# Two-layer metaformer forward pass with neighbourhood attention, expert mixing and masked steps

A Trainium2 kernel in raw Bass, and a series of changes to it. Each change is traced through the code, then its result is given.

The kernel keeps the whole batch in SBUF as `T` = 2 tiles of 128 partitions and runs two metaformer layers, followed by a run-time `While` loop over the unmasked attention and feed-forward steps. TensorE does centring, variances, projections and scatters into the eight banks of `PS`; ScalarE does squares, `Ln`, `Exp`, Gelu and most PSUM evacuation; VectorE and GpSimd do products, maxima and reciprocals, and the sync queue moves most of the data. Each `layernorm` centres with a matmul, squares on ScalarE, averages on TensorE, forms `rstd` as `Exp` of -0.5 times `Ln`, spreads it with `widen`, and multiplies on VectorE. Order between engines comes only from explicit semaphores with absolute counts, such as `var_rdy` and `rstd_rdy`, which rise by one per layernorm, as does `log_rdy`, which orders ScalarE's own `Ln` and `Exp`. Several instructions on one engine often share the increment attached to the last of them, as the `eps6` and `eps5` memsets share `eps_set`.

## The inputs

The reference program's inputs, by name, type and shape:

~~~text
x: float32 [8, 32, 24, 24]
L0_conv_W_trans: float32 [96, 32]
L0_ffn_gate_w: float32 [16, 32]
L0_ffn_gate_b: float32 [16]
L0_ffn_weight1: float32 [16, 33, 128]
L0_ffn_weight2: float32 [16, 129, 32]
L1_conv_Wconv: float32 [32, 32]
L1_conv_bconv: float32 [32]
L1_conv_Wa: float32 [81, 81]
L1_conv_ba: float32 [81]
L1_conv_Wb: float32 [81, 81]
L1_conv_bb: float32 [81]
L1_conv_Wc: float32 [81, 81]
L1_conv_bc: float32 [81]
L1_ffn_ffn_w1: float32 [33, 19, 32, 128]
L1_ffn_ffn_b1: float32 [33, 19, 128]
L1_ffn_ffn_w2: float32 [33, 19, 128, 32]
L1_ffn_ffn_b2: float32 [33, 19, 32]
L1_ffn_wq: float32 [33, 19, 32, 32]
L1_ffn_wk: float32 [33, 19, 32, 32]
L1_ffn_wv: float32 [33, 19, 32, 32]
L1_ffn_wo: float32 [33, 19, 32, 32]
L1_ffn_attn_mask: bool [33, 19]
L1_ffn_ffn_mask: bool [33, 19]
~~~

## The kernel

This version passes the check below. Parts that the changes do not touch are left out, as marked.

~~~python
from contextlib import ExitStack
import concourse.bass as bass
import numpy as np
from concourse import mybir
B, C, HH, WW = 8, 32, 24, 24
S = HH * WW
P = 128
TB = P // C
T = B // TB
HS = S // 2
HEADS, HD, NBR = 4, C // 4, 9
PW = WW + 2
QS = S // 4
TRI = 3
E_, H1, K_ = 16, 128, 8
SC_, NCH = 96, S // 96
FULL, TAIL = S // P, S % P
R, NP = 9, 3
R2, NPT = R * R, NP * NP
RV = HH // NP
V2 = RV * RV
BAND = NP * V2
GRP = P // NPT
NGRP = -(-B * C // GRP)
GW = GRP * NPT
ALL = NGRP - 1
END = B * C - ALL * GRP
GW_END = END * NPT
GV, GV_END = GW + V2, GW_END + V2
NB_, NOPS = 33, 19
MWORDS = -(-NB_ * NOPS // 4)
NONE = 4 * 1000
INV = 1.0 / R
_COLS = [("idn", P), ("cen", P), ("mean", T * 32), ("heads", T * P), ("hsum", T * 32), ("own", B), ("blk", GV), ("blk_end", GV_END),
         ("ebias", P), ("istep", NB_)]
OFF, _o = {}, 0
for _n, _w in _COLS:
    OFF[_n] = (_o, _o + _w)
    _o += _w
NCST = _o
def constant_table():
    t = np.zeros((P, NCST), np.float32)
    p = np.arange(P)
    def put(name, a):
        t[:a.shape[0], OFF[name][0]:OFF[name][0] + a.shape[1]] = a
    same = (p[:, None] // C == p[None, :] // C).astype(np.float32)
    put("idn", np.eye(P, dtype=np.float32))
    put("cen", np.eye(P, dtype=np.float32) - same / C)
    bg = p // HD
    for t_ in range(T):
        a = np.zeros((P, 32), np.float32)
        for g in range(HEADS):
            a[p, (t_ * TB + p // C) * HEADS + g] = np.float32(1 / C)
        t[:, OFF["mean"][0] + 32 * t_:OFF["mean"][0] + 32 * (t_ + 1)] = a
        a = np.zeros((P, 32), np.float32)
        a[p, t_ * TB * HEADS + bg] = 1
        t[:, OFF["hsum"][0] + 32 * t_:OFF["hsum"][0] + 32 * (t_ + 1)] = a
        b = np.zeros((P, P), np.float32)
        for q in range(4):
            b[32 * q + t_ * TB * HEADS + bg, p] = 1
        t[:, OFF["heads"][0] + P * t_:OFF["heads"][0] + P * (t_ + 1)] = b
    put("own", (p[:, None] % B == np.arange(B)).astype(np.float32))
    g = np.arange(GW)
    put("blk", np.concatenate([(g[:, None] % GRP == g[None, :] % GRP).astype(np.float32) * np.float32(INV),
                               np.ones((GW, V2), np.float32)], 1))
    put("blk_end", np.concatenate([(g[:GW_END, None] % END == g[None, :GW_END] % END).astype(np.float32) * np.float32(INV),
                                   np.ones((GW_END, V2), np.float32)], 1))
    e = np.arange(E_)
    put("ebias", (e[:, None] == p[None, :] // B).astype(np.float32))
    put("istep", 4 * NOPS * np.arange(NB_, dtype=np.float32)[None, :])
    return t
def row_table():
    return 4 * np.arange(NB_ * NOPS, dtype=np.float32)[None, :]
def metaformer(nc, x, L0_conv_W_trans, L0_ffn_gate_w, L0_ffn_gate_b, L0_ffn_weight1, L0_ffn_weight2,
               L1_conv_Wconv, L1_conv_bconv, L1_conv_Wa, L1_conv_ba, L1_conv_Wb, L1_conv_bb, L1_conv_Wc,
               L1_conv_bc, L1_ffn_ffn_w1, L1_ffn_ffn_b1, L1_ffn_ffn_w2, L1_ffn_ffn_b2, L1_ffn_wq, L1_ffn_wk,
               L1_ffn_wv, L1_ffn_wo, L1_ffn_attn_mask, L1_ffn_ffn_mask, consts, row_codes, out):
    f32, i32, u32, u8 = mybir.dt.float32, mybir.dt.int32, mybir.dt.uint32, mybir.dt.uint8
    ALU, ACT, AX = mybir.AluOpType, mybir.ActivationFunctionType, mybir.AxisListType
    ctx = ExitStack()
    with ctx:
        def sb(name, shape, dt=f32):
            return ctx.enter_context(nc.sbuf_tensor(name, shape, dt))
        def sem(name):
            return ctx.enter_context(nc.semaphore(name))
        cst = sb("cst", [P, NCST])
        def con(name, rows=P, first=0):
            return cst[first:first + rows, OFF[name][0]:OFF[name][1]]
        idn = con("idn")
        prods = sb("prods", [P, T, NBR + 1, S])
        x_in = prods[:, :, NBR, :]
        xs = [None] + [sb(f"x{i}", [P, T, S]) for i in (1, 2, 3)]
        sq = sb("sq", [P, T, S])
        xc = sb("xc", [P, T, S])
        vlog = sb("vlog", [P, QS])
        rstd = sb("rstd", [P, QS])
        y = sb("y", [P, T, S])
        q_sb = sb("q_sb", [P, T, S])
        kpad = sb("kpad", [P, T, HH + 2, PW])
        vpad = sb("vpad", [P, T, HH + 2, PW])
        w_nat = sb("w_nat", [96, C])
        gw_nat = sb("gw_nat", [E_, C])
        wc_nat = sb("wc_nat", [C, C])
        qkv_bd = sb("qkv_bd", [P, 3, P])
        gate_bd = sb("gate_bd", [P, T, P])
        conv_bd = sb("conv_bd", [P, P])
        att = sb("att", [P, NBR, QS])
        attn = sb("attn", [P, NBR, QS])
        smax2 = sb("smax2", [P, 2, QS])
        smax = sb("smax", [P, QS])
        srec = sb("srec", [P, QS])
        gb = sb("gb", [P, 1])
        logit = sb("logit", [P, S])
# ... lines 114 to 145 left out
        fw1 = sb("fw1", [P, H1])
        fw2 = sb("fw2", [H1, C])
        fb1 = sb("fb1", [H1, 1])
        fb2 = sb("fb2", [P, 1])
        fb2_row = sb("fb2_row", [1, C])
        one = sb("one", [1, 1])
        tok_h = sb("tok_h", [H1, 1])
        token = sb("token", [1, C])
        relu_h = prods[:, 0, 0:B, :]
        eps5 = sb("eps5", [P, 1])
        eps6 = sb("eps6", [P, 1])
        mask32 = sb("mask32", [1, 2, MWORDS], i32)
        mask8 = mask32[:, :, :].bitcast(u8)
        maskf = sb("maskf", [1, 2, NB_ * NOPS])
        both = sb("both", [1, NB_ * NOPS])
        anyf = sb("anyf", [1, NB_ * NOPS])
        rowc = sb("rowc", [1, NB_ * NOPS])
        code = sb("code", [1, NB_, NOPS])
        rmax = sb("rmax", [1, 8])
# ... lines 165 to 183 left out
        aw = sb("aw", [C, 4, C])
        PS = ctx.enter_context(nc.psum_tensor("PS", [P, 8, 512], f32))
        x_ld = [sem(f"x_ld{i}") for i in range(3)]
        c0_in, c1_in, c2_in, gb_ld, w_ld, wconv_ld, ew_ld, mask_ld, out_st = (
            sem(n) for n in ("c0_in", "c1_in", "c2_in", "gb_ld", "w_ld", "wconv_ld", "ew_ld", "mask_ld", "out_st"))
        border0, sq_set, eps_set, bd_zero, xT_ones, code_st = (
            sem(n) for n in ("border0", "sq_set", "eps_set", "bd_zero", "xT_ones", "code_st"))
        wT_done, wT_copied, mab_done, mab_copied = (
            sem(n) for n in ("wT_done", "wT_copied", "mab_done", "mab_copied"))
        xc_rdy, xc_copied, sq_rdy, var_rdy, log_rdy, rstd_rdy, rwide_rdy, y_rdy = (
            sem(n) for n in ("xc_rdy", "xc_copied", "sq_rdy", "var_rdy", "log_rdy", "rstd_rdy", "rwide_rdy", "y_rdy"))
        qkv_done, qkv_rdy, prod_rdy, gprod_rdy, score_rdy, smax_rdy, sdiff_rdy, sexp_rdy, ssum_rdy = (
            sem(n) for n in ("qkv_done", "qkv_rdy", "prod_rdy", "gprod_rdy", "score_rdy", "smax_rdy", "sdiff_rdy", "sexp_rdy",
                             "ssum_rdy"))
        srec_rdy, norm_dve, norm_pool, spread_rdy, tap_rdy, padd_rdy, vadd_rdy = (
            sem(n) for n in ("srec_rdy", "norm_dve", "norm_pool", "spread_rdy", "tap_rdy", "padd_rdy", "vadd_rdy"))
        x1_part, x1_half, x1_rdy, x2_rdy, x3_rdy = (
            sem(n) for n in ("x1_part", "x1_half", "x1_rdy", "x2_rdy", "x3_rdy"))
        logit_done, logit_rdy, yT_done, yT_rdy, top_rdy, ntop_rdy, rest_rdy, share_rdy, prob_rdy, prec_rdy = (
            sem(n) for n in ("logit_done", "logit_rdy", "yT_done", "yT_rdy", "top_rdy", "ntop_rdy", "rest_rdy",
                             "share_rdy", "prob_rdy", "prec_rdy"))
        pick_rdy, pickT_done, pickT_rdy, pool_done, pool_dve, pool_act, hid_done, hid_rdy = (
            sem(n) for n in ("pick_rdy", "pickT_done", "pickT_rdy", "pool_done", "pool_dve", "pool_act", "hid_done",
                             "hid_rdy"))
        eo_done, eobd_rdy, scat_done, ewc_sum, ewc_rdy, scat_copied = (
            sem(n) for n in ("eo_done", "eobd_rdy", "scat_done", "ewc_sum", "ewc_rdy", "scat_copied"))
        pT_done, xT_rdy, u_done, u_rdy, gram_done, gram_rdy, cval_rdy, yv_done, yv_rdy, back_done = (
            sem(n) for n in ("pT_done", "xT_rdy", "u_done", "u_rdy", "gram_done", "gram_rdy", "cval_rdy", "yv_done",
                             "yv_rdy", "back_done"))
        late_rdy, next_rdy, h_upd, row_done, ctl_step, ctrl_rdy, fw_ld, aw_ld = (
            sem(n) for n in ("late_rdy", "next_rdy", "h_upd", "row_done", "ctl_step", "ctrl_rdy", "fw_ld", "aw_ld"))
        fw1_ld, fb1_ld, fb2_ld, x3b_rdy, fw_free, z_done, fin_rdy = (
            sem(n) for n in ("fw1_ld", "fb1_ld", "fb2_ld", "x3b_rdy", "fw_free", "z_done", "fin_rdy"))
        f1_done, relu_act, relu_dve, tok1_done, tok_relu, tok_done, tok_rdy, pool_steps = (
            sem(n) for n in ("f1_done", "relu_act", "relu_dve", "tok1_done", "tok_relu", "tok_done", "tok_rdy",
                             "pool_steps"))
        wc_rep = sem("wc_rep")
        tail_rdy, bc_ld, bc_set = (sem(n) for n in ("tail_rdy", "bc_ld", "bc_set"))
        row2_done, row2_rdy, row3_rdy = (sem(n) for n in ("row2_done", "row2_rdy", "row3_rdy"))
        waited, wide_first = sem("waited"), sem("wide_first")
        at_pe, at_dve, at_act = (sem(n) for n in ("at_pe", "at_dve", "at_act"))
        def half(t, first=0, step=2):
            return PS[:, first + step * t:first + step * t + 2, 0:HS]
        def quarters(a, t):
            return a[:, t, 0:S].rearrange("p (q s) -> p q s", q=4)
        def wide(i, t):
            if i == 3:
                return PS[:, VB[i] + 2 * t:VB[i] + 2 * t + 2, 0:HS].rearrange("p b (q s) -> p b q s", q=2)
            return PS[:, VB[i]:VB[i] + 4, t * QS:(t + 1) * QS]
        def wide_out(i, t, q):
            if i == 3:
                return PS[:, VB[i] + 2 * t + q // 2, (q % 2) * QS:(q % 2 + 1) * QS]
            return PS[:, VB[i] + q, t * QS:(t + 1) * QS]
        def wide_of(i, a, t):
            if i == 3:
                return a[:, t, 0:S].rearrange("p (b q s) -> p b q s", b=2, q=2)
            return quarters(a, t)
        def band_of(t, q):
            return cst[32 * q:32 * q + 32, OFF["heads"][0] + P * t:OFF["heads"][0] + P * (t + 1)]
        XB, VB = ((0, 2), (2, 0), (0, 6), (0, 2)), (4, 4, 2, 4)
        def cut(a, t):
            return a[:, t, 0:S].rearrange("p (g s) -> p g s", g=2)
        def patches(a, i):
            return a.rearrange("p (r i c j) -> p i j r c", r=RV, i=NP, c=RV)[:, i, :, :, :]
        def band(first, i):
            return PS[:, first + i // 2, (i % 2) * BAND:(i % 2 + 1) * BAND].rearrange("p (j r c) -> p j r c", j=NP, r=RV)
        def piece(i, t, g):
            return PS[:, XB[i][t] + g, 0:HS], slice(g * HS, (g + 1) * HS)
        def rows_of(a, i):
            return a.rearrange("p q (r i c j) -> p i q r c j", r=2, i=NP, c=RV)[:, i, :, :, :, :]
        def rows24(a):
            return a.rearrange("p g (r c) -> p g r c", c=WW)
        def inner(a, t):
            return a[:, t, 1:1 + HH, 1:1 + WW].rearrange("p (g r) c -> p g r c", g=2)
        QKV = [(0, 0, 0), (1, 0, 2), (0, 1, 4), (1, 1, 6), (2, 0, 0), (2, 1, 4)]
        Q_BANK = 0
        SCORE = (2, 3, 6)
        WT, WG = HS, HS + 96
        RING = ((0, 1), (4, 5), (6, 7))
        SUM_BANK = 7
        NDVE = 6
        GROUPS = T * NBR // TRI
        def ring(p):
            return RING[p % len(RING)]
        def taps(a, t, q, dy):
            v = a[:, t, 6 * q + dy:6 * q + dy + 6, 0:WW]
            return bass.AP(v.tensor, v.offset, [v.ap[0], [1, TRI], [PW, 6], [1, WW]])
        QUADS = [(g, min(4, NGRP - g)) for g in range(0, NGRP, 4)]
        GRAM_BANK = [2, 4, 6, 2, 4]
        YV_BANK = [0, 1, 6, 7, 2]
        BACK_BANK = [0, 4]
        MAB_BANK = [6, 7, 5, 0, 1]
        PICK_BANK = (7, 2)
        PROB_BANK = 2
        HID_BANK, EOUT_BANK = 4, 5
        SLOT = (0, 4)
        Z_BANK = (0, 6)
        WIDE_ORDER = ([(t, q) for t in range(T) for q in range(4)],
                      [(0, 0), (0, 2), (1, 1), (1, 3), (0, 1), (0, 3), (1, 0), (1, 2)])
        TOK = (4, 0)
        NHALF = 2 * T
        PAIRS = -(-NPT // 2)
        APE_I, ADVE_I, AACT_I = 3, 7, 1
        APE_B, ADVE_B, AACT_B = 2 + NCH * APE_I, 3 + NCH * ADVE_I, NCH * AACT_I
        FW_DMAS = 16 * 2
        ADVE_R = 1 + B * ADVE_B
        def pool_src(j, e):
            a = PS[j * C:(j + 1) * C, 3, e * B + j:e * B + j + 1]
            return bass.AP(a.tensor, a.offset, [a.ap[0], [TB * B, TB], [P + TB, T]])
        def pool_dst(j, e):
            a = pool_bd[e * C:(e + 1) * C, :, :].rearrange("c g (e t b) -> c e b g t", e=TB, t=T)
            return a[:, e, j, :, :]
        def gate_cols(j):
            a = gate_bd[j * C:(j + 1) * C, 0, j:j + 1]
            return bass.AP(a.tensor, a.offset, [a.ap[0], [P + TB, T], [B, E_]])
        def hid_cells():
            a = hid_x[:, 0, 0:B]
            return bass.AP(a.tensor, a.offset, [a.ap[0], [TB * 32, TB], [32 + B, TB], [1, B]])
        def flat2(a):
            return a.rearrange("p (g s) -> p g s", g=2)
        x_sem = (None, x1_rdy, x2_rdy, x3_rdy)
        y_sem = (y_rdy, y_rdy, y_rdy, h_upd)
        def pair(i):
            return min(2, NPT - 2 * i)
        def runs(a, i):
            return a[:, 0:ALL * GW].rearrange("k (g q) -> k g q", q=GW)[:, :, 2 * i * GRP:(2 * i + pair(i)) * GRP]
        def u_runs(i):
            return uT[:, 0:ALL * GV].rearrange("k (g q) -> k g q", q=GV)[:, :, 2 * i * GRP:(2 * i + pair(i)) * GRP]
        def gram_cells(k, n):
            return PS[0:GW, GRAM_BANK[k]:GRAM_BANK[k] + n // 2, 0:2 * GV].rearrange("p b (g c) -> p b g c", g=2)
        def by_patch(a, i):
            return a[:, 0:ALL * GW].rearrange("k (g p j) -> k p g j", g=ALL, p=NPT)[:, 2 * i:2 * i + pair(i), :, :]
        def gw_of(g):
            return GW if g < NGRP - 1 else GW_END
        def wait_for(eng, signal, value):
            eng.wait_ge(signal, value)
            if not isinstance(value, int):
                eng.sem_inc(waited, 1)
        def band_add(vec, t, i):
            px = slice(i * BAND, (i + 1) * BAND)
            return vec.tensor_tensor(patches(y[:, t, :], i), xs[3][:, t, px].rearrange("p (j r c) -> p j r c", j=NP, r=RV),
                                     h[:, t, px].rearrange("p (j r c) -> p j r c", j=NP, r=RV), ALU.add)
        def final_add(vec, t):
            for i in range(NP):
                last = band_add(vec, t, i)
            last.then_inc(fin_rdy, 1)
        block = ctx.enter_context(nc.Block())
        @block.sync
        def _(sp):
            for g in range(2):
                sp.dma_start(cut(x_in, 0)[:, g, :], x[0:TB].rearrange("b c h w -> (b c) (h w)")[:, g * HS:(g + 1) * HS]).then_inc(x_ld[g], 16)
            sp.dma_start(w_nat[:, :], L0_conv_W_trans).then_inc(w_ld, 16)
            sp.dma_start(gw_nat[:, :], L0_ffn_gate_w).then_inc(w_ld, 16)
            sp.dma_start(wc_nat[:, :], L1_conv_Wconv).then_inc(w_ld, 16)
            sp.dma_start(cst[:, OFF["mean"][0]:OFF["hsum"][0]], consts[:, OFF["mean"][0]:OFF["hsum"][0]]).then_inc(c1_in, 16)
            sp.dma_start(cst[:, OFF["hsum"][0]:], consts[:, OFF["hsum"][0]:]).then_inc(c2_in, 16)
            sp.dma_start(gb[:, :], L0_ffn_gate_b.rearrange("(e o) -> e o", o=1).to_broadcast([E_, B]).unsqueeze(2)).then_inc(gb_ld, 16)
            sp.dma_start(mask32[0:1, 0, :], L1_ffn_attn_mask).then_inc(mask_ld, 16)
            sp.dma_start(mask32[0:1, 1, :], L1_ffn_ffn_mask).then_inc(mask_ld, 16)
            sp.dma_start(rowc[:, :], row_codes).then_inc(mask_ld, 16)
            for i, (w, b) in enumerate(((L1_conv_Wa, L1_conv_ba), (L1_conv_Wb, L1_conv_bb), (L1_conv_Wc, L1_conv_bc))):
                dst = (wa, wb, wc)[i]
                sp.dma_start(dst[:, 0:V2].rearrange("o (r c) -> o r c", r=RV),
                             w.rearrange("o (r c) -> o r c", r=R)[:, 0:RV, 0:RV]).then_inc(wconv_ld, 16)
                sp.dma_start(dst[:, V2:V2 + 1], b.rearrange("(p o) -> p o", o=1)).then_inc(wconv_ld, 16)
            sp.dma_start(bc_all[:, :], L1_conv_bconv.partition_broadcast(P)).then_inc(bc_ld, 16)
            for e in range(TB):
                sp.dma_start(ew1[e * C:(e + 1) * C, :, :],
                             L0_ffn_weight1[e::TB, 0:C, :].rearrange("g c h -> c g h")).then_inc(ew_ld, 16)
            sp.dma_start(eb1[:, :], L0_ffn_weight1[:, C, :]).then_inc(ew_ld, 16)
            sp.dma_start(ew2[:, :, 0, :], L0_ffn_weight2[:, 0:H1, :].rearrange("e h c -> h e c")).then_inc(ew_ld, 16)
            sp.dma_start(eb2[:, 0, :], L0_ffn_weight2[:, H1, :]).then_inc(ew_ld, 16)
            steps, cr, row_no = (sp.alloc_register(n) for n in ("sp_steps", "sp_code", "sp_row"))
            sp.reg_mov(steps, 0)
            sp.wait_ge(border0, 1)
            sp.wait_ge(ctrl_rdy, 1)
            sp.reg_load(cr, ctrl[0:1, 0:1])
            with sp.While(lambda: sp.snap(cr) < NONE):
                c_ = sp.snap(cr, min_val=0, max_val=4 * NB_ * NOPS - 1)
                sp.reg_mov(row_no, c_ >> 2)
                rw = sp.snap(row_no, min_val=0, max_val=NB_ * NOPS - 1)
                def of_step(w):
                    if len(w.shape) == 4:
                        return w.rearrange("b o c d -> (b o) c d")[bass.ds(rw, 1), :, :].rearrange("o c d -> (o c) d")
                    return w.rearrange("b o c -> (b o) c")[bass.ds(rw, 1), :].rearrange("o c -> c o")
                with sp.If((c_ & 2) > 0):
                    for i, w in enumerate((L1_ffn_wq, L1_ffn_wk, L1_ffn_wv, L1_ffn_wo)):
                        sp.dma_start(aw[:, i, :], of_step(w)).then_inc(aw_ld, 16)
                with sp.If((c_ & 1) > 0):
                    wait_for(sp, fw_free, sp.snap(steps, min_val=0, max_val=NB_) + 1)
                    sp.dma_start(fw1[:, :],
                                 of_step(L1_ffn_ffn_w1).unsqueeze(0).to_broadcast([TB, C, H1])).then_inc(fw1_ld, 16)
                    sp.dma_start(fb1[:, :], of_step(L1_ffn_ffn_b1)).then_inc(fb1_ld, 16)
                    sp.dma_start(fw2[:, :], of_step(L1_ffn_ffn_w2)).then_inc(fw_ld, 16)
                    sp.dma_start(fb2_row[:, :], of_step(L1_ffn_ffn_b2).rearrange("c o -> o c")).then_inc(fw_ld, 16)
                    sp.dma_start(fb2[:, :], of_step(L1_ffn_ffn_b2).unsqueeze(0).to_broadcast([TB, C, 1])).then_inc(fb2_ld, 16)
                sp.reg_add(steps, steps, 1)
                wait_for(sp, ctrl_rdy, sp.snap(steps) + 1)
                sp.reg_load(cr, ctrl[0:1, 0:1])
            done = T * sp.snap(steps, min_val=0, max_val=NB_)
            for t in range(T):
                wait_for(sp, fin_rdy, done + t + 1)
                sp.dma_start(out[t * TB:(t + 1) * TB].rearrange("b c h w -> (b c) (h w)"), y[:, t, :]).then_inc(out_st, 16)
            sp.wait_ge(out_st, 16 * T)
        @block.gpsimd
        def _(pool):
            nc.gpsimd.memset(sq[:, 0, 0:HS], 0.0).then_inc(sq_set, 1)
            nc.gpsimd.memset(eps6[:, :], 1e-6)
            nc.gpsimd.memset(eps5[:, :], 1e-5).then_inc(eps_set, 1)
            nc.gpsimd.memset(qkv_bd[:, :, :], 0.0)
            nc.gpsimd.memset(gate_bd[:, :, :], 0.0)
            nc.gpsimd.memset(conv_bd[:, :], 0.0).then_inc(bd_zero, 1)
            nc.gpsimd.memset(kpad[:, :, :, :], 0.0)
            nc.gpsimd.memset(pool_bd[:, :, :], 0.0)
            nc.gpsimd.memset(hid_x[:, :, :], 0.0)
            nc.gpsimd.memset(one[:, :], 1.0)
            nc.gpsimd.memset(late[:, :], 0.0)
            nc.gpsimd.memset(vpad[:, :, :, :], 0.0).then_inc(border0, 1)
# ... lines 402 to 417 left out
            for m in (1, 2):
                ns = slice(m * TRI, (m + 1) * TRI)
                nc.gpsimd.tensor_tensor(attn[:, ns, :], att[:, ns, :], srec[:, :].unsqueeze(1).to_broadcast([P, TRI, QS]),
                                        ALU.mult).then_inc(norm_pool, 1)
            def tap(n):
                return prods[:, n // NBR, n % NBR, :]
            def into(a, b):
                return nc.gpsimd.tensor_tensor(tap(a), tap(a), tap(b), ALU.add).then_inc(padd_rdy, 1)
# ... lines 426 to 477 left out
            pool.wait_ge(code_st, 5)
            nc.gpsimd.tensor_scalar(bits, bits, -float(NONE), None, ALU.add).then_inc(code_st, 1)
            pool.wait_ge(code_st, 6)
            nc.gpsimd.tensor_tensor(bits, bits, anyf[:, :], ALU.mult).then_inc(code_st, 1)
            pool.wait_ge(code_st, 7)
            nc.gpsimd.tensor_scalar(bits, bits, float(NONE), None, ALU.add).then_inc(code_st, 1)
            for t in range(T):
                pool.wait_ge(h_upd, t + 1)
# ... lines 486 to 488 left out
        def _(pe):
            def keep_clock(n, bank, width=HS):
                for i in range(n):
                    nc.tensor.matmul(PS[:, bank, 0:width], sq[:, 0, 0:P], sq[:, 0, 0:width], start=True, stop=True)
            def centre(i, src, t):
                for g in range(2):
                    pe.wait_ge(*((x_ld[(g, 2)[t]], 16) if i == 0 else (x_sem[i], t + 1)))
                    nc.tensor.matmul(PS[:, XB[i][t] + g, 0:HS], con("cen"), cut(src, t)[:, g, :],
                                     start=True, stop=True).then_inc(xc_rdy, 1)
            def variances(i):
                mean = con("mean").rearrange("p (t m) -> p t m", t=T)
                for t in range(T):
                    for q in range(4):
                        if q % 2 == 0:
                            pe.wait_ge(sq_rdy, 2 * (T * i + t) + q // 2 + 1)
                        last = nc.tensor.matmul(PS[32 * q:32 * q + 32, VB[i], 0:QS], mean[:, t, :], sq[:, t, q * QS:(q + 1) * QS],
                                                start=(t == 0), stop=(t == T - 1), skip_group_check=True)
                last.then_inc(var_rdy, 1)
                if i != 2:
                    keep_clock(2, VB[i] + 1)
                    keep_clock(1, VB[i] + 1, 96)
            def widen(i):
                pe.wait_ge(rstd_rdy, i + 1)
                for k, (t, q) in enumerate(WIDE_ORDER[i == 3]):
                    if i == 3 and k == 2 * T:
# ... lines 514 to 516 left out
                    if i == 3 and k == 2 * T - 1:
                        last.then_inc(wide_first, 1)
                last.then_inc(rwide_rdy, 1)
                if i < 2:
                    pe.wait_ge(xc_copied, T * i + 1)
                    keep_clock(1, XB[i][0] + 1)
            def layernorm(i, src):
                for t in range(T):
                    centre(i, src, t)
                variances(i)
                widen(i)
# ... lines 528 to 532 left out
            pe.wait_ge(w_ld, 16 * 3)
            pe.wait_ge(xc_copied, 1)
            nc.tensor.transpose(PS[0:C, 0, WT:WT + 96], w_nat[:, :], idn[0:96, 0:96])
            nc.tensor.transpose(PS[0:C, 0, WG:WG + E_], gw_nat[:, :], idn[0:E_, 0:E_])
# ... lines 537 to 540 left out
            def qkv_product(i):
                w, t, bank = QKV[i]
                pe.wait_ge(y_rdy, t + 1)
                if i == 0:
                    pe.wait_ge(wT_copied, 2)
                if i == 1:
                    pe.wait_ge(xc_copied, T)
                if i >= 4:
                    pe.wait_ge(prod_rdy, NDVE * (i - 3))
# ... lines 550 to 585 left out
            def add_in(t, src, first=False, last=False):
                for g in range(2):
                    done = nc.tensor.matmul(PS[:, XB[1][t] + g, 0:HS], con("cen"), src[:, g * HS:(g + 1) * HS],
                                            start=first, stop=last, skip_group_check=True)
                    if last:
                        done.then_inc(xc_rdy, 1)
            def add_tap(n, last=False):
                add_in(n // NBR, prods[:, n // NBR, n % NBR, :], last=last)
# ... lines 594 to 637 left out
            def preload(t):
                for g in range(2):
                    nc.tensor.matmul(PS[:, XB[2][t] + g, 0:HS], idn, cut(xc, t)[:, g, :], start=True, stop=False,
                                     skip_group_check=True)
            for t in range(T):
                pe.wait_ge(xc_copied, 2 * T)
                pe.wait_ge(y_rdy, T + t + 1)
                for g in range(2):
                    last = nc.tensor.matmul(PS[:, g, 0:HS], gate_bd[:, t, :], cut(y, t)[:, g, :],
# ... lines 647 to 676 left out
            def scatter(t, kind):
                for g in range(2):
                    last = nc.tensor.matmul(PS[:, XB[2][t] + g, 0:HS], eout_bd[:, kind, TB * t:TB * (t + 1), :].rearrange("p b c -> p (b c)"),
                                            pick[:, g * HS:(g + 1) * HS], start=(kind == 0), stop=True, skip_group_check=True)
                    if kind == 1:
                        last.then_inc(xc_rdy, 1)
                if kind == 0:
                    last.then_inc(scat_done, 1)
# ... lines 685 to 709 left out
            pe.wait_ge(eobd_rdy, 2)
            pe.wait_ge(xc_copied, 2 * T + 1)
            scatter(0, 0)
            widen(2)
            pe.wait_ge(xc_copied, 2 * T + 2)
            scatter(1, 0)
            def pixels_out(i):
                if i < T:
                    pe.wait_ge(scat_copied, i + 1)
                pe.wait_ge(y_rdy, 2 * T + T * (i + 1 if i < 2 else NP))
                for t in range(T):
                    for k in range(pair(i)):
# ... lines 722 to 784 left out
            def first_token(h_, bank):
                nc.tensor.transpose(PS[0:1, bank, 0:C], h_[0:C, 0, 0:1], idn[0:C, 0:C]).then_inc(row_done, 1)
# ... lines 787 to 822 left out
            keep_clock(1, 1)
            pe.wait_ge(xc_copied, 4 * T)
            with pe.While(lambda: pe.snap(cr) < NONE):
                c_ = pe.snap(cr, min_val=0, max_val=4 * NB_ * NOPS - 1)
# ... lines 827 to 886 left out
        def _(act):
            act.dma_start(cst[:, 0:OFF["mean"][0]], consts[:, 0:OFF["mean"][0]]).then_inc(c0_in, 16)
            act.dma_start(x_in[:, 1, :], x[TB:B].rearrange("b c h w -> (b c) (h w)")).then_inc(x_ld[2], 16)
            def layernorm(i, eps):
                def squares(t):
                    for g in range(2):
                        act.wait_ge(xc_rdy, 2 * (T * i + t) + g + 1)
                        src, px = piece(i, t, g)
                        nc.scalar.activation(sq[:, t, px], src, ACT.Square).then_inc(sq_rdy, 1)
                def keep(t):
                    nc.scalar.copy(cut(xc, t), half(0, XB[i][t])).then_inc(xc_copied, 1)
                squares(0)
                keep(0)
                squares(1)
                act.wait_ge(var_rdy, i + 1)
                nc.scalar.activation(vlog[:, :], PS[:, VB[i], 0:QS], ACT.Ln, bias=eps[:, :]).then_inc(log_rdy, 1)
                act.wait_ge(log_rdy, i + 1)
                nc.scalar.activation(rstd[:, :], vlog[:, :], ACT.Exp, scale=-0.5).then_inc(rstd_rdy, 1)
                keep(1)
            def log_exp_table():
                nc.scalar.preload_act_table_set("natural_log_exp_and_others")
            act.wait_ge(eps_set, 1)
            log_exp_table()
            layernorm(0, eps6)
            act.wait_ge(border0, 1)
            def qkv_out(i):
                w, t, bank = QKV[i]
                act.wait_ge(qkv_done, i + 1)
                src = PS[:, bank:bank + 2, 0:HS]
                if w == 0:
                    nc.scalar.copy(cut(q_sb, t), src).then_inc(qkv_rdy, 1)
                else:
                    nc.scalar.copy(inner((kpad, vpad)[w - 1], t), rows24(src)).then_inc(qkv_rdy, 1)
            for i in range(5):
                qkv_out(i)
            act.wait_ge(mab_done, 1)
            act.wait_ge(xT_ones, 2)
            nc.scalar.copy(mab[0:V2 + 1, 0:V2 + 1], PS[0:V2 + 1, 7, 0:V2 + 1])
            nc.scalar.copy(wcT[0:V2 + 1, :].rearrange("k (r c) -> k r c", r=RV),
                           PS[0:V2 + 1, 7, P:P + R2].rearrange("k (r c) -> k r c", r=R)[:, 0:RV, 0:RV]).then_inc(mab_copied, 1)
            for m in range(NBR // TRI):
                act.wait_ge(sdiff_rdy, m + 1)
                nc.scalar.activation(att[:, m * TRI:(m + 1) * TRI, :], att[:, m * TRI:(m + 1) * TRI, :], ACT.Exp,
                                     scale=HD ** -0.5).then_inc(sexp_rdy, 1)
            qkv_out(5)
            layernorm(1, eps5)
            act.wait_ge(gb_ld, 16)
            for g in range(2):
                act.wait_ge(logit_done, g + 1)
                nc.scalar.activation(logit[:, g * HS:(g + 1) * HS], PS[:, g, 0:HS], ACT.Identity,
                                     bias=gb[:, :]).then_inc(logit_rdy, 1)
            act.wait_ge(ntop_rdy, 1)
            nc.scalar.activation(half(0, PROB_BANK), flat2(logit[:, :]), ACT.Exp, bias=ntop[:, :],
                                 accum_out=psum_[:, :]).then_inc(prob_rdy, 1)
            act.wait_ge(prec_rdy, 1)
            nc.scalar.activation(share[:, :], idn, ACT.Copy, scale=prec[:, :]).then_inc(share_rdy, 1)
            for c in range(0, FULL + 1, 2):
                act.wait_ge(yT_done, c // 2 + 1)
                n, w = (2, P) if c < FULL else (1, TAIL)
                nc.scalar.copy(yT[0:w, c:c + n, :, :].rearrange("k c t p -> k (c t p)"), PS[0:w, 4 + c // 2, 0:n * T * P]).then_inc(yT_rdy, 1)
            nc.scalar.preload_act_table(ACT.Gelu)
            act.wait_ge(x1_half, 1)
            act.wait_ge(x1_rdy, 1)
            act.wait_ge(mab_copied, 1)
            nc.scalar.copy(uT[:, 0:ALL * GV].rearrange("k (g q) -> k g q", q=GV)[:, :, GW:GV],
                           wcT[:, :].unsqueeze(1).to_broadcast([P, ALL, V2]))
            nc.scalar.copy(uT[:, ALL * GV + GW_END:ALL * GV + GV_END], wcT[:, :]).then_inc(wc_rep, 1)
            act.wait_ge(pool_done, 1)
            act.wait_ge(border0, 1)
            for j in (2, 3):
                for e in range(TB):
                    last = nc.scalar.copy(pool_dst(j, e), pool_src(j, e))
            last.then_inc(pool_act, 1)
            act.wait_ge(hid_done, 1)
            nc.scalar.activation(hid_cells(), PS[:, HID_BANK, 0:P].rearrange("p (g e b) -> p g e b", g=TB, e=TB), ACT.Gelu).then_inc(hid_rdy, 1)
            log_exp_table()
            layernorm(2, eps6)
            for t in range(T):
                act.wait_ge(scat_done, t + 1)
                nc.scalar.copy(cut(h, t), half(0, XB[2][t])).then_inc(scat_copied, 1)
            act.wait_ge(x1_half, 1)
            act.wait_ge(x1_rdy, 1)
            for i in range(PAIRS):
                act.wait_ge(u_done, i + 1)
                n, bank = pair(i) * GRP * ALL, MAB_BANK[i]
# ... lines 972 to 975 left out
            def by_group(first, n):
                a = yvT[:, first:first + GRP]
                return bass.AP(a.tensor, a.offset, [a.ap[0], [2 * GRP, n], [B * C, NPT], [1, GRP]])
# ... lines 979 to 998 left out
            with act.While(lambda: act.snap(cr) < NONE):
                c_ = act.snap(cr, min_val=0, max_val=4 * NB_ * NOPS - 1)
                with act.If((c_ & 2) > 0):
                    na = act.snap(runs_a, min_val=0, max_val=NB_)
                    with act.Fori(0, B) as b:
                        with act.Fori(0, NCH) as i:
                            wait_for(act, at_dve, na * ADVE_R + 1 + b * ADVE_B + 2 + i * ADVE_I + 3)
                            nc.scalar.activation(prow[:, :].rearrange("p (g s) -> p g s", g=2), PS[0:SC_, 0:2, 0:HS], ACT.Exp,
                                                 scale=C ** -0.5, bias=nmax[:, 1:2], accum_out=rsum[:, :]).then_inc(at_act, 1)
                    act.reg_add(runs_a, runs_a, 1)
                with act.If((c_ & 1) > 0):
                    nf = act.snap(runs_f, min_val=0, max_val=NB_)
                    wait_for(act, fb2_ld, nf * 16 + 16)
                    for t in range(T):
                        nc.scalar.activation(x3b[:, t, :], xs[3][:, t, :], ACT.Identity, bias=fb2[:, :]).then_inc(x3b_rdy, 1)
                    wait_for(act, fb1_ld, nf * 16 + 16)
                    bank, col = TOK
                    wait_for(act, tok1_done, nf + 1)
                    nc.scalar.activation(tok_h[:, :], PS[:, bank, col:col + 1], ACT.Relu, bias=fb1[:, :]).then_inc(tok_relu, 1)
                    wait_for(act, tok_done, nf + 1)
                    nc.scalar.copy(token[:, :], PS[0:1, bank, col:col + C]).then_inc(tok_rdy, 1)
                    for k in range(NHALF):
                        t, g = divmod(k, 2)
                        wait_for(act, f1_done, nf * NHALF + k + 1)
                        nc.scalar.activation(relu_h[:, t * TB:t * TB + 2, g * HS:(g + 1) * HS], half(0, SLOT[k % 2]),
                                             ACT.Relu, bias=fb1[:, :]).then_inc(relu_act, 1)
                    for t in range(T):
                        wait_for(act, fin_rdy, T + T * act.snap(steps, min_val=0, max_val=NB_) + t + 1)
                        nc.scalar.activation(h[:, t, 0:2 * BAND], PS[:, Z_BANK[t], 0:2 * BAND], ACT.Identity, bias=fb2[:, :])
                        nc.scalar.activation(h[:, t, 2 * BAND:S], PS[:, Z_BANK[t] + 1, 0:BAND], ACT.Identity,
                                             bias=fb2[:, :]).then_inc(h_upd, 1)
                    act.reg_add(runs_f, runs_f, 1)
                act.reg_add(steps, steps, 1)
                wait_for(act, ctrl_rdy, act.snap(steps, min_val=1, max_val=NB_) + 1)
                act.reg_load(cr, ctrl[0:1, 0:1])
        @block.vector
        def _(dve):
            dve.wait_ge(bd_zero, 1)
            dve.wait_ge(wT_done, 1)
            for j in range(TB):
                rows = slice(j * C, (j + 1) * C)
                last = nc.vector.tensor_copy(qkv_bd[rows, :, j * C:(j + 1) * C], PS[0:C, 0, WT:WT + 96].rearrange("p (s o) -> p s o", s=3))
            last.then_inc(wT_copied, 1)
            def layernorm(i, dst, between=None):
                if i == 0:
                    for j in range(TB):
                        rows = slice(j * C, (j + 1) * C)
                        nc.vector.tensor_copy(gate_cols(j), PS[0:C, 0, WG:WG + E_].unsqueeze(1).to_broadcast([C, T, E_]))
                        last = nc.vector.tensor_copy(conv_bd[rows, j * C:(j + 1) * C], PS[0:C, 0, WG + E_:WG + E_ + C])
                    last.then_inc(wT_copied, 1)
                if between:
                    between()
                dve.wait_ge(rwide_rdy, i + 1)
                if i == 2:
                    dve.wait_ge(xc_copied, T * i + T)
                    for b in range(NP):
                        if b == NP - 1:
                            copy_turned(0)
                        for t in range(T):
                            nc.vector.tensor_tensor(y[:, t, b * BAND:(b + 1) * BAND].rearrange("p (j q r c) -> p q r c j", j=NP, q=4, c=RV),
                                                    rows_of(wide(i, t), b), rows_of(quarters(xc, t), b), ALU.mult).then_inc(y_rdy, 1)
                    return
                for t in range(T):
                    dve.wait_ge(xc_copied, T * i + t + 1)
                    nc.vector.tensor_tensor(wide_of(i, dst, t), wide(i, t), wide_of(i, xc, t), ALU.mult).then_inc(y_sem[i], 1)
            layernorm(0, y)
# ... lines 1065 to 1073 left out
            dve.wait_ge(score_rdy, 2)
            nc.vector.tensor_reduce(smax2[:, 0, :], PS[:, SCORE[0]:SCORE[0] + 2, 0:TRI * QS].rearrange("p b (m s) -> p s b m", s=QS), AX.XY, ALU.max)
            dve.wait_ge(score_rdy, 3)
            nc.vector.tensor_reduce(smax2[:, 1, :], PS[:, SCORE[2], 0:TRI * QS].rearrange("p (m s) -> p s m", s=QS), AX.X,
                                    ALU.max).then_inc(smax_rdy, 1)
            dve.wait_ge(smax_rdy, 1)
            nc.vector.tensor_tensor(smax[:, :], smax2[:, 0, :], smax2[:, 1, :], ALU.max).then_inc(smax_rdy, 1)
            dve.wait_ge(smax_rdy, 2)
            part = [P, TRI, QS]
            for m in range(NBR // TRI):
                nc.vector.tensor_tensor(att[:, m * TRI:(m + 1) * TRI, :], PS[:, SCORE[m], 0:TRI * QS].rearrange("p (m s) -> p m s", s=QS),
# ... lines 1085 to 1092 left out
            dve.wait_ge(ssum_rdy, 1)
            nc.vector.reciprocal(srec[:, :], PS[:, SUM_BANK, 0:QS]).then_inc(srec_rdy, 1)
            dve.wait_ge(srec_rdy, 1)
            nc.vector.tensor_tensor(attn[:, 0:TRI, :], att[:, 0:TRI, :], srec[:, :].unsqueeze(1).to_broadcast(part),
# ... lines 1097 to 1113 left out
            dve.wait_ge(top_rdy, 1)
            nc.vector.tensor_scalar(ntop[:, :], top8[:, 0:1], -1.0, None, ALU.mult).then_inc(ntop_rdy, 1)
            nc.vector.match_replace(rest[:, :], top8[:, :], logit[:, :], -3e38).then_inc(rest_rdy, 1)
            dve.wait_ge(rest_rdy, 1)
            dve.wait_ge(prob_rdy, 1)
            nc.vector.reciprocal(prec[:, :], psum_[:, :]).then_inc(prec_rdy, 1)
            for g in range(2):
                cells = slice(g * HS, (g + 1) * HS)
# ... lines 1122 to 1172 left out
            CTL = 3
# ... lines 1174 to 1177 left out
                def between(k):
                    if k in after:
                        after[k]()
# ... lines 1181 to 1196 left out
            def strike_out(n):
                wait_for(dve, next_rdy, n + 1)
                nc.vector.tensor_scalar(late[:, :], con("istep", 1), nextf[:, :], float(NONE), ALU.is_le, ALU.mult).then_inc(late_rdy, 1)
            dve.sem_inc(fw_free, 1)
            dve.wait_ge(yv_rdy, 1)
# ... lines 1202 to 1228 left out
            with dve.While(lambda: dve.snap(cr) < NONE):
                c_ = dve.snap(cr, min_val=0, max_val=4 * NB_ * NOPS - 1)
                with dve.If((c_ & 2) > 0):
# ... lines 1232 to 1236 left out
                    with dve.Fori(0, B) as b:
# ... lines 1238 to 1245 left out
                        with dve.Fori(0, NCH) as i:
# ... lines 1247 to 1252 left out
                            wait_for(dve, at_dve, di + 2)
                            nc.vector.tensor_scalar(nmax[:, 1:2], nmax[:, 0:1], C ** -0.5, None, ALU.mult).then_inc(at_dve, 1)
                            wait_for(dve, at_act, (na * B + b) * AACT_B + i + 1)
                            nc.vector.reciprocal(rrec[:, :], rsum[:, :]).then_inc(at_dve, 1)
                            wait_for(dve, at_dve, di + 4)
                            nc.vector.tensor_scalar(arow[:, :], prow[:, :], rrec[:, :], None, ALU.mult).then_inc(at_dve, 1)
                            wait_for(dve, at_pe, pi + 2)
                            nc.vector.tensor_copy(aT[:, :, :].rearrange("k (g c) q -> k g (c q)", g=2), PS[0:SC_, 2:4, 0:HS]).then_inc(at_dve, 1)
# ... lines 1261 to 1295 left out
def kernel(**inputs):
# ... lines 1297 to 1300 left out
    for name, a in inputs.items():
# ... lines 1302 to 1307 left out
        args[name] = nc.dram_tensor("in_" + name, a.shape, mybir.dt.from_np(a.dtype), kind="ExternalInput").ap()
    arrays["consts"] = constant_table()
    args["consts"] = nc.dram_tensor("consts", (P, NCST), mybir.dt.float32, kind="ExternalInput").ap()
    arrays["row_codes"] = row_table()
    args["row_codes"] = nc.dram_tensor("row_codes", (1, NB_ * NOPS), mybir.dt.float32, kind="ExternalInput").ap()
    args["out"] = nc.dram_tensor("result", (B, C, HH, WW), mybir.dt.float32, kind="ExternalOutput").ap()
# ... lines 1314 to 1316 left out
~~~

## The check

Each version is built for the chip and then run in the instruction-level simulator with its race detector on. The run must end, and the outputs must be finite and agree with the reference within bounds. A version can fail by a data race (a PSUM bank conflict among them), a semaphore race, a deadlock, NaN or inf, wrong values, a read of memory that it has not written, or a refusal by the build. The simulator fills memory that was never written with NaN and refuses most reads of bytes that still belong to an earlier tile.

## Change 1, to the kernel above

This one passes the check and is taken as given; a later change starts from it.

~~~diff
--- before.py
+++ after.py
@@ -152,6 +152,8 @@
         tok_h = sb("tok_h", [H1, 1])
         token = sb("token", [1, C])
         relu_h = prods[:, 0, 0:B, :]
+        tab = sb("tab", [1, 1])
+        tab_out = sb("tab_out", [1, 1])
         eps5 = sb("eps5", [P, 1])
         eps6 = sb("eps6", [P, 1])
         mask32 = sb("mask32", [1, 2, MWORDS], i32)
~~~

## Change 2, to the kernel above

This one passes the check and is taken as given; some later changes start from it.

~~~diff
--- before.py
+++ after.py
@@ -92,7 +92,7 @@
         xs = [None] + [sb(f"x{i}", [P, T, S]) for i in (1, 2, 3)]
         sq = sb("sq", [P, T, S])
         xc = sb("xc", [P, T, S])
-        vlog = sb("vlog", [P, QS])
+        std = sb("std", [P, QS])
         rstd = sb("rstd", [P, QS])
         y = sb("y", [P, T, S])
         q_sb = sb("q_sb", [P, T, S])
@@ -152,6 +152,7 @@
         tok_h = sb("tok_h", [H1, 1])
         token = sb("token", [1, C])
         relu_h = prods[:, 0, 0:B, :]
+        tab = sb("tab", [1, 1])
         eps5 = sb("eps5", [P, 1])
         eps6 = sb("eps6", [P, 1])
         mask32 = sb("mask32", [1, 2, MWORDS], i32)
@@ -190,8 +191,8 @@
             sem(n) for n in ("border0", "sq_set", "eps_set", "bd_zero", "xT_ones", "code_st"))
         wT_done, wT_copied, mab_done, mab_copied = (
             sem(n) for n in ("wT_done", "wT_copied", "mab_done", "mab_copied"))
-        xc_rdy, xc_copied, sq_rdy, var_rdy, log_rdy, rstd_rdy, rwide_rdy, y_rdy = (
-            sem(n) for n in ("xc_rdy", "xc_copied", "sq_rdy", "var_rdy", "log_rdy", "rstd_rdy", "rwide_rdy", "y_rdy"))
+        xc_rdy, xc_copied, sq_rdy, var_rdy, std_rdy, rstd_rdy, rwide_rdy, y_rdy = (
+            sem(n) for n in ("xc_rdy", "xc_copied", "sq_rdy", "var_rdy", "std_rdy", "rstd_rdy", "rwide_rdy", "y_rdy"))
         qkv_done, qkv_rdy, prod_rdy, gprod_rdy, score_rdy, smax_rdy, sdiff_rdy, sexp_rdy, ssum_rdy = (
             sem(n) for n in ("qkv_done", "qkv_rdy", "prod_rdy", "gprod_rdy", "score_rdy", "smax_rdy", "sdiff_rdy", "sexp_rdy",
                              "ssum_rdy"))
@@ -389,6 +390,7 @@
         def _(pool):
             nc.gpsimd.memset(sq[:, 0, 0:HS], 0.0).then_inc(sq_set, 1)
             nc.gpsimd.memset(eps6[:, :], 1e-6)
+            nc.gpsimd.memset(tab[:, :], 0.0)
             nc.gpsimd.memset(eps5[:, :], 1e-5).then_inc(eps_set, 1)
             nc.gpsimd.memset(qkv_bd[:, :, :], 0.0)
             nc.gpsimd.memset(gate_bd[:, :, :], 0.0)
@@ -899,15 +901,14 @@
                 keep(0)
                 squares(1)
                 act.wait_ge(var_rdy, i + 1)
-                nc.scalar.activation(vlog[:, :], PS[:, VB[i], 0:QS], ACT.Ln, bias=eps[:, :]).then_inc(log_rdy, 1)
-                act.wait_ge(log_rdy, i + 1)
-                nc.scalar.activation(rstd[:, :], vlog[:, :], ACT.Exp, scale=-0.5).then_inc(rstd_rdy, 1)
+                nc.scalar.activation(std[:, :], PS[:, VB[i], 0:QS], ACT.Sqrt, bias=eps[:, :]).then_inc(std_rdy, 1)
                 keep(1)
-            def log_exp_table():
-                nc.scalar.preload_act_table_set("natural_log_exp_and_others")
+            def load_table(f):
+                nc.scalar.activation(tab[:, :], tab[:, :], f)
             act.wait_ge(eps_set, 1)
-            log_exp_table()
+            load_table(ACT.Sqrt)
             layernorm(0, eps6)
+            load_table(ACT.Exp)
             act.wait_ge(border0, 1)
             def qkv_out(i):
                 w, t, bank = QKV[i]
@@ -929,7 +930,9 @@
                 nc.scalar.activation(att[:, m * TRI:(m + 1) * TRI, :], att[:, m * TRI:(m + 1) * TRI, :], ACT.Exp,
                                      scale=HD ** -0.5).then_inc(sexp_rdy, 1)
             qkv_out(5)
+            load_table(ACT.Sqrt)
             layernorm(1, eps5)
+            load_table(ACT.Exp)
             act.wait_ge(gb_ld, 16)
             for g in range(2):
                 act.wait_ge(logit_done, g + 1)
@@ -959,7 +962,7 @@
             last.then_inc(pool_act, 1)
             act.wait_ge(hid_done, 1)
             nc.scalar.activation(hid_cells(), PS[:, HID_BANK, 0:P].rearrange("p (g e b) -> p g e b", g=TB, e=TB), ACT.Gelu).then_inc(hid_rdy, 1)
-            log_exp_table()
+            load_table(ACT.Sqrt)
             layernorm(2, eps6)
             for t in range(T):
                 act.wait_ge(scat_done, t + 1)
@@ -1008,6 +1011,7 @@
                     act.reg_add(runs_a, runs_a, 1)
                 with act.If((c_ & 1) > 0):
                     nf = act.snap(runs_f, min_val=0, max_val=NB_)
+                    load_table(ACT.Relu)
                     wait_for(act, fb2_ld, nf * 16 + 16)
                     for t in range(T):
                         nc.scalar.activation(x3b[:, t, :], xs[3][:, t, :], ACT.Identity, bias=fb2[:, :]).then_inc(x3b_rdy, 1)
@@ -1040,6 +1044,8 @@
                 last = nc.vector.tensor_copy(qkv_bd[rows, :, j * C:(j + 1) * C], PS[0:C, 0, WT:WT + 96].rearrange("p (s o) -> p s o", s=3))
             last.then_inc(wT_copied, 1)
             def layernorm(i, dst, between=None):
+                dve.wait_ge(std_rdy, i + 1)
+                nc.vector.reciprocal(rstd[:, :], std[:, :]).then_inc(rstd_rdy, 1)
                 if i == 0:
                     for j in range(TB):
                         rows = slice(j * C, (j + 1) * C)
~~~

## Change 3, on top of change 2

~~~diff
--- before.py
+++ after.py
@@ -930,9 +930,7 @@
                 nc.scalar.activation(att[:, m * TRI:(m + 1) * TRI, :], att[:, m * TRI:(m + 1) * TRI, :], ACT.Exp,
                                      scale=HD ** -0.5).then_inc(sexp_rdy, 1)
             qkv_out(5)
-            load_table(ACT.Sqrt)
             layernorm(1, eps5)
-            load_table(ACT.Exp)
             act.wait_ge(gb_ld, 16)
             for g in range(2):
                 act.wait_ge(logit_done, g + 1)
@@ -947,7 +945,7 @@
                 act.wait_ge(yT_done, c // 2 + 1)
                 n, w = (2, P) if c < FULL else (1, TAIL)
                 nc.scalar.copy(yT[0:w, c:c + n, :, :].rearrange("k c t p -> k (c t p)"), PS[0:w, 4 + c // 2, 0:n * T * P]).then_inc(yT_rdy, 1)
-            nc.scalar.preload_act_table(ACT.Gelu)
+            load_table(ACT.Gelu)
             act.wait_ge(x1_half, 1)
             act.wait_ge(x1_rdy, 1)
             act.wait_ge(mab_copied, 1)
~~~

The change drops the `load_table` calls around `layernorm(1, eps5)` and replaces the Gelu preload with `load_table(ACT.Gelu)`. Two things are to be checked: whether the in-place chain on `tab` through `Sqrt`, `Exp`, `Gelu` and `Relu` stays ordered and inside each function's domain, and whether `Sqrt` in `layernorm(1, eps5)` and the later `Exp` on `logit` each run with their own table active.

`tab` starts at 0.0 from the GpSimd memset ahead of the `eps_set` increment. The calls left are `Sqrt`, `Exp`, `Gelu`, `Sqrt` and one `Relu` per feed-forward trip, so `tab` goes 0, 1, about 0.841, about 0.917, and stays there. Both `Sqrt` inputs are non-negative.

ScalarE's queue is strict FIFO, but neighbouring ACTIVATEs of at least 186 ns overlap by about 93 ns, so the order is to come from waits between the calls that cover the earlier one. `layernorm` 0, 1 and 2 stand after the first `Sqrt`, the `Exp` and the second `Sqrt`; each raises `sq_rdy` by 4 and waits for the next `var_rdy`. Eleven ScalarE instructions separate `Gelu` from the second `Sqrt`, with a wait for `hid_done`, which follows `pool_act`, among them, and at least twelve separate two `Relu` calls, with waits for `fin_rdy`, which follow `x3b_rdy`, among them. The chain is ordered.

The removed calls carried no wait and no increment. The Trainium skill, "ScalarE: Activation LUTs", states that a compiler pass places a table load before every activation that needs one. `ACT.Sqrt` into `std` and `ACT.Exp` on `logit` each get their own set; only an early load is gone.

Verdict: it passes the check.

Result: the version passed the check.

## Change 4, on top of change 1

~~~diff
--- before.py
+++ after.py
@@ -391,6 +391,7 @@
         def _(pool):
             nc.gpsimd.memset(sq[:, 0, 0:HS], 0.0).then_inc(sq_set, 1)
             nc.gpsimd.memset(eps6[:, :], 1e-6)
+            nc.gpsimd.memset(tab[:, :], 1.0)
             nc.gpsimd.memset(eps5[:, :], 1e-5).then_inc(eps_set, 1)
             nc.gpsimd.memset(qkv_bd[:, :, :], 0.0)
             nc.gpsimd.memset(gate_bd[:, :, :], 0.0)
@@ -905,11 +906,12 @@
                 act.wait_ge(log_rdy, i + 1)
                 nc.scalar.activation(rstd[:, :], vlog[:, :], ACT.Exp, scale=-0.5).then_inc(rstd_rdy, 1)
                 keep(1)
-            def log_exp_table():
-                nc.scalar.preload_act_table_set("natural_log_exp_and_others")
+            def load_table(f):
+                nc.scalar.activation(tab_out[:, :], tab[:, :], f)
             act.wait_ge(eps_set, 1)
-            log_exp_table()
+            load_table(ACT.Ln)
             layernorm(0, eps6)
+            load_table(ACT.Exp)
             act.wait_ge(border0, 1)
             def qkv_out(i):
                 w, t, bank = QKV[i]
@@ -931,7 +933,9 @@
                 nc.scalar.activation(att[:, m * TRI:(m + 1) * TRI, :], att[:, m * TRI:(m + 1) * TRI, :], ACT.Exp,
                                      scale=HD ** -0.5).then_inc(sexp_rdy, 1)
             qkv_out(5)
+            load_table(ACT.Ln)
             layernorm(1, eps5)
+            load_table(ACT.Exp)
             act.wait_ge(gb_ld, 16)
             for g in range(2):
                 act.wait_ge(logit_done, g + 1)
@@ -946,7 +950,7 @@
                 act.wait_ge(yT_done, c // 2 + 1)
                 n, w = (2, P) if c < FULL else (1, TAIL)
                 nc.scalar.copy(yT[0:w, c:c + n, :, :].rearrange("k c t p -> k (c t p)"), PS[0:w, 4 + c // 2, 0:n * T * P]).then_inc(yT_rdy, 1)
-            nc.scalar.preload_act_table(ACT.Gelu)
+            load_table(ACT.Gelu)
             act.wait_ge(x1_half, 1)
             act.wait_ge(x1_rdy, 1)
             act.wait_ge(mab_copied, 1)
@@ -961,7 +965,7 @@
             last.then_inc(pool_act, 1)
             act.wait_ge(hid_done, 1)
             nc.scalar.activation(hid_cells(), PS[:, HID_BANK, 0:P].rearrange("p (g e b) -> p g e b", g=TB, e=TB), ACT.Gelu).then_inc(hid_rdy, 1)
-            log_exp_table()
+            load_table(ACT.Ln)
             layernorm(2, eps6)
             for t in range(T):
                 act.wait_ge(scat_done, t + 1)
@@ -1010,6 +1014,7 @@
                     act.reg_add(runs_a, runs_a, 1)
                 with act.If((c_ & 1) > 0):
                     nf = act.snap(runs_f, min_val=0, max_val=NB_)
+                    load_table(ACT.Relu)
                     wait_for(act, fb2_ld, nf * 16 + 16)
                     for t in range(T):
                         nc.scalar.activation(x3b[:, t, :], xs[3][:, t, :], ACT.Identity, bias=fb2[:, :]).then_inc(x3b_rdy, 1)
~~~

The change replaces the explicit table preloads with one-element activations from `tab`, set to 1.0 by GpSimd, into `tab_out`, and adds further such calls. Two things are to be checked: whether the memset of `tab` is complete and visible to ScalarE once `eps_set` reaches 1, and whether the repeated unsignalled writes of `tab_out` are ordered among themselves and read by nothing.

GpSimd issues the memsets of `eps6`, `tab` and `eps5` in that order, and `eps_set` is raised by the last. Each Q7 core is strict FIFO, and the Trainium skill, "GPSIMD Engine Reference", counts an instruction complete when all eight cores have their writes landed in SBUF. `tab` lies on one partition, served by core 0, which reaches its share of `eps5` only after it. `act.wait_ge(eps_set, 1)` stands before the first `load_table(ACT.Ln)`, so 1.0 is visible. No call writes `tab`: `Ln` gives 0, `Exp` 2.718, `Gelu` 0.841 and `Relu` 1, all finite.

The version it starts from only declares `tab_out`, so `load_table` is its single access, a write. Six calls run in straight line and one `Relu` per feed-forward trip. Between neighbours stand 8, 11, 8, 7 and 11 other ScalarE instructions, then `layernorm(2, eps6)`, and at least 12 between trips. Between neighbours ScalarE also passes a wait that covers the earlier call: `log_rdy` in each `layernorm`, `sdiff_rdy` after the first `Exp`, `prec_rdy` after the second, `hid_done` after `Gelu`, and `fin_rdy` between trips; so the writes keep their order, and no read exists to race with them.

Verdict: it passes the check.

Result: the version passed the check.

## Change 5, on top of change 4

~~~diff
--- before.py
+++ after.py
@@ -153,7 +153,6 @@
         token = sb("token", [1, C])
         relu_h = prods[:, 0, 0:B, :]
         tab = sb("tab", [1, 1])
-        tab_out = sb("tab_out", [1, 1])
         eps5 = sb("eps5", [P, 1])
         eps6 = sb("eps6", [P, 1])
         mask32 = sb("mask32", [1, 2, MWORDS], i32)
@@ -907,7 +906,7 @@
                 nc.scalar.activation(rstd[:, :], vlog[:, :], ACT.Exp, scale=-0.5).then_inc(rstd_rdy, 1)
                 keep(1)
             def load_table(f):
-                nc.scalar.activation(tab_out[:, :], tab[:, :], f)
+                nc.scalar.activation(tab[:, :], tab[:, :], f)
             act.wait_ge(eps_set, 1)
             load_table(ACT.Ln)
             layernorm(0, eps6)
~~~

The change removes `tab_out` and makes `load_table` read and write `tab` in place. Two things are to be checked: whether the value each call leaves in `tab`, starting from 1.0, lies in the domain of the next call's function, and whether each call's write of `tab` has landed before the next call reads it, with no semaphore on either.

`tab` holds 1.0 when `act.wait_ge(eps_set, 1)` passes. In place, the calls then run `Ln`, `Exp`, `Ln`, `Exp`, `Gelu`, `Ln`, and `Relu` once per feed-forward trip. The values are 0, 1, 0, 1, about 0.841, about -0.173, and then 0 for every `Relu`. The three inputs of `Ln` are 1, 1 and 0.841, all well above zero, and the other calls get 0, 0, 1 and -0.173 or 0, where `Exp`, `Gelu` and `Relu` are finite. Every result is finite.

Around each of the three `Ln` calls the next use of `tab` comes after a whole `layernorm`, in which ScalarE waits for `log_rdy` 1, 2 and 3, raised by an `Ln` it issued later than the call. From the first `Exp` to the second `Ln` stand eleven ScalarE instructions, from the second `Exp` to `Gelu` seven, from `Gelu` to the last `Ln` eleven, and between two `Relu` calls at least twelve. Between those calls ScalarE also passes waits that cover the earlier one: `sdiff_rdy` after the first `Exp`, `prec_rdy` after the second, `hid_done` after `Gelu`, and `fin_rdy` between two `Relu` calls. By these waits each write of `tab` has ended before the next call reads it.

Verdict: it passes the check.

Result: the version passed the check.

## Change 6, on top of change 2

~~~diff
--- before.py
+++ after.py
@@ -947,7 +947,7 @@
                 act.wait_ge(yT_done, c // 2 + 1)
                 n, w = (2, P) if c < FULL else (1, TAIL)
                 nc.scalar.copy(yT[0:w, c:c + n, :, :].rearrange("k c t p -> k (c t p)"), PS[0:w, 4 + c // 2, 0:n * T * P]).then_inc(yT_rdy, 1)
-            nc.scalar.preload_act_table(ACT.Gelu)
+            load_table(ACT.Gelu)
             act.wait_ge(x1_half, 1)
             act.wait_ge(x1_rdy, 1)
             act.wait_ge(mab_copied, 1)
~~~

The change replaces `nc.scalar.preload_act_table(ACT.Gelu)` with `load_table(ACT.Gelu)`, a one-element activation on `tab` in place. Two things are to be checked: whether the value that Gelu leaves in `tab` is in the domain of the following `load_table(ACT.Sqrt)`, and whether the new read and write of `tab` are ordered against the `load_table` calls on either side.

`tab` begins at 0.0. The calls before the new one are `Sqrt`, `Exp`, `Sqrt`, `Exp`, which leave 0, 1, 1 and about 2.718. `load_table(ACT.Gelu)` turns 2.718 into about 2.709, and `load_table(ACT.Sqrt)` turns that into about 1.646; `Relu` then keeps 1.646 on every trip. The input of `Sqrt` is positive, so it lies in the domain.

After `load_table(ACT.Exp)` ScalarE runs two `logit` activations, the `Exp` that raises `prob_rdy`, the `share` copy and three `yT` copies. VectorE waits for `prob_rdy` 1 before raising `prec_rdy`, and ScalarE waits for `prec_rdy` 1 before `share`, so the new call follows a round trip through VectorE. After it stand two `uT` copies, eight `pool_dst` copies and the `hid_cells()` activation before `load_table(ACT.Sqrt)`. ScalarE waits for `hid_done` before the `hid_cells()` activation, and `hid_done` follows `pool_act`, which the last of its `pool_dst` copies raises after the new call. The wait for `prec_rdy` on one side and the wait for `hid_done` on the other leave each access to `tab` finished before the next.

Verdict: it passes the check.

Result: the version passed the check.

## Change 7, on top of change 4

~~~diff
--- before.py
+++ after.py
@@ -153,7 +153,6 @@
         token = sb("token", [1, C])
         relu_h = prods[:, 0, 0:B, :]
         tab = sb("tab", [1, 1])
-        tab_out = sb("tab_out", [1, 1])
         eps5 = sb("eps5", [P, 1])
         eps6 = sb("eps6", [P, 1])
         mask32 = sb("mask32", [1, 2, MWORDS], i32)
@@ -391,7 +390,7 @@
         def _(pool):
             nc.gpsimd.memset(sq[:, 0, 0:HS], 0.0).then_inc(sq_set, 1)
             nc.gpsimd.memset(eps6[:, :], 1e-6)
-            nc.gpsimd.memset(tab[:, :], 1.0)
+            nc.gpsimd.memset(tab[:, :], 0.0)
             nc.gpsimd.memset(eps5[:, :], 1e-5).then_inc(eps_set, 1)
             nc.gpsimd.memset(qkv_bd[:, :, :], 0.0)
             nc.gpsimd.memset(gate_bd[:, :, :], 0.0)
@@ -907,7 +906,7 @@
                 nc.scalar.activation(rstd[:, :], vlog[:, :], ACT.Exp, scale=-0.5).then_inc(rstd_rdy, 1)
                 keep(1)
             def load_table(f):
-                nc.scalar.activation(tab_out[:, :], tab[:, :], f)
+                nc.scalar.activation(tab[:, :], tab[:, :], f)
             act.wait_ge(eps_set, 1)
             load_table(ACT.Ln)
             layernorm(0, eps6)
~~~

The change removes `tab_out`, makes `load_table` work in place on `tab`, and sets `tab` to 0.0 instead of 1.0. Two things are to be checked: whether every `load_table` call, `load_table(ACT.Ln)` included, receives an input for which its result is acceptable to the check, and whether each in-place write of `tab` is ordered before the next call's read.

GpSimd now writes 0.0 into `tab` ahead of the `eps5` memset that raises `eps_set`, so the value is in place when `act.wait_ge(eps_set, 1)` passes. The next ScalarE line is `load_table(ACT.Ln)`, which runs `nc.scalar.activation(tab[:, :], tab[:, :], f)`. It gives no `bias` and no `scale`, so the argument of the logarithm is exactly 0. The `Ln` inside `layernorm` differs: it adds `bias=eps[:, :]`, which keeps a zero variance at 1e-6 or 1e-5. Here the logarithm of 0 is minus infinity, written straight into `tab`, in the first call, before `layernorm(0, eps6)` starts.

The order of the in-place writes is not what decides. A whole `layernorm` with its `log_rdy` wait separates this call from `load_table(ACT.Exp)`, on a strict FIFO queue.

On a chip nothing would be harmed, since `tab` feeds only `load_table` and `Exp` of minus infinity is 0. The check demands finite values, and the one element of `tab` is already not finite after the first activation of the kernel.

Verdict: it produces NaN or inf.

Result: the version produced NaN or inf.

~~~text
NonfiniteError: dt.float32@tab_set:[[1, 1], [1, 1]]_acted has 1 nonfinite elements, 100%
~~~

## Change 8, on top of change 4

~~~diff
--- before.py
+++ after.py
@@ -153,7 +153,6 @@
         token = sb("token", [1, C])
         relu_h = prods[:, 0, 0:B, :]
         tab = sb("tab", [1, 1])
-        tab_out = sb("tab_out", [1, 1])
         eps5 = sb("eps5", [P, 1])
         eps6 = sb("eps6", [P, 1])
         mask32 = sb("mask32", [1, 2, MWORDS], i32)
@@ -391,7 +390,6 @@
         def _(pool):
             nc.gpsimd.memset(sq[:, 0, 0:HS], 0.0).then_inc(sq_set, 1)
             nc.gpsimd.memset(eps6[:, :], 1e-6)
-            nc.gpsimd.memset(tab[:, :], 1.0)
             nc.gpsimd.memset(eps5[:, :], 1e-5).then_inc(eps_set, 1)
             nc.gpsimd.memset(qkv_bd[:, :, :], 0.0)
             nc.gpsimd.memset(gate_bd[:, :, :], 0.0)
@@ -907,7 +905,7 @@
                 nc.scalar.activation(rstd[:, :], vlog[:, :], ACT.Exp, scale=-0.5).then_inc(rstd_rdy, 1)
                 keep(1)
             def load_table(f):
-                nc.scalar.activation(tab_out[:, :], tab[:, :], f)
+                nc.scalar.activation(tab[:, :], tab[:, :], f)
             act.wait_ge(eps_set, 1)
             load_table(ACT.Ln)
             layernorm(0, eps6)
@@ -950,7 +948,7 @@
                 act.wait_ge(yT_done, c // 2 + 1)
                 n, w = (2, P) if c < FULL else (1, TAIL)
                 nc.scalar.copy(yT[0:w, c:c + n, :, :].rearrange("k c t p -> k (c t p)"), PS[0:w, 4 + c // 2, 0:n * T * P]).then_inc(yT_rdy, 1)
-            load_table(ACT.Gelu)
+            nc.scalar.preload_act_table(ACT.Gelu)
             act.wait_ge(x1_half, 1)
             act.wait_ge(x1_rdy, 1)
             act.wait_ge(mab_copied, 1)
@@ -1014,7 +1012,6 @@
                     act.reg_add(runs_a, runs_a, 1)
                 with act.If((c_ & 1) > 0):
                     nf = act.snap(runs_f, min_val=0, max_val=NB_)
-                    load_table(ACT.Relu)
                     wait_for(act, fb2_ld, nf * 16 + 16)
                     for t in range(T):
                         nc.scalar.activation(x3b[:, t, :], xs[3][:, t, :], ACT.Identity, bias=fb2[:, :]).then_inc(x3b_rdy, 1)
~~~

The change removes `tab_out` and the memset of `tab`, makes `load_table` work in place, restores the Gelu preload and drops `load_table(ACT.Relu)`. Two things are to be checked: whether `tab` has been written by some instruction before the first `load_table(ACT.Ln)` reads it, and whether each later in-place call reads a settled value in its function's domain.

`tab` came in with three things: its `[1, 1]` declaration, the memset to 1.0 and the line in `load_table`. This diff deletes the memset. `eps_set` is still raised by the `eps5` memset, but what stands before that increment now is only `sq`, `eps6` and `eps5`. ScalarE passes `act.wait_ge(eps_set, 1)` and issues `load_table(ACT.Ln)`, that is `nc.scalar.activation(tab[:, :], tab[:, :], f)`. The instruction takes its input from `tab` before it can store its own result there, and `load_table` is the only writer left. The element it reads was never written, so the very first activation on ScalarE reads uninitialised SBUF, and the simulator refuses it.

The later calls, `Exp`, `Ln`, `Exp` and `Ln`, would each read the result of the call before, so their domain hangs on the same undefined start; they are never reached. The restored Gelu preload touches no SBUF tensor.

On a chip the call would read leftover bytes and only `tab` would carry them, so the outputs would not change; the rule broken is the simulator's.

Verdict: it reads memory that it has not written, or goes out of bounds.

Result: the version read memory that it had not written, or went out of bounds.

~~~text
RuntimeError: Attempt to read data for sbuf tensor tab (id: 70) accessed memory that's uninitialized
~~~
